# A change to a kernel

A Trainium2 kernel in Tile for eight cores. Each change is traced through the code before it is run; then its result is given, and at the end why.

## The inputs

From the reference program:

~~~python
kernel_name = 'mk_perceiver_d1_seqx_r4_c2b384'
~~~

The reference program's inputs, by name, type and shape, before any split over the cores:

~~~text
x: bfloat16 [32, 32, 256]
ctx_1024: bfloat16 [32, 257, 256]
L0_xattn_Wq: bfloat16 [256, 256]
L0_xattn_bq: bfloat16 [256]
L0_xattn_Wk: bfloat16 [256, 256]
L0_xattn_bk: bfloat16 [256]
L0_xattn_Wv: bfloat16 [256, 256]
L0_xattn_bv: bfloat16 [256]
L0_attn_Wq: bfloat16 [256, 1024]
L0_attn_Wk: bfloat16 [256, 1024]
L0_attn_Wv: bfloat16 [256, 1024]
L0_attn_Wo: bfloat16 [1024, 256]
L0_attn_W_feat: bfloat16 [64, 128]
L0_ffn_w1: bfloat16 [1024, 256]
L0_ffn_w2: bfloat16 [256, 1024]
~~~

## The kernel

This version passes the check below.

~~~python
from concourse import bass, mybir
from concourse.masks import make_identity
from concourse.kernels.custom_comms.mesh import tile_mesh_allgather_device
ACT = mybir.ActivationFunctionType
ALU = mybir.AluOpType
AX = mybir.AxisListType
BF = mybir.dt.bfloat16
I16 = mybir.dt.int16
F32 = mybir.dt.float32
GROUPS = [list(range(8))]
def input_shard_spec():
    core = ("core_a", "core_b", "hbm")
    return {"x": (core, None, None), "ctx_1024": (core, None, None),
            "L0_ffn_w1": (core, None), "L0_ffn_w2": (None, core)}
UNSCALED = 3
SCHEDULE = (
    "MB 3 | PW | P0 4 | LR | P1 2 | XR | XM | P2 5 | E1 D | P3 0 | E0 D | S1 A | V0 1 | E3 A | S0 D | L1 "
    "6 3 | VE0 A | S3 D | L0 2 4 | Xb1 | E2 D | L3 0 1 | Xa1 | S2 D | q0 3 | Xb0 | Aa1 5 | q1 | Ab1 | Xa0 "
    "| q2 | L2 6 3 | K1 | q3 | q4 D | Xb3 | q6 D | N1 4 | q5 D | Xa2 | Aa0 5 | Ya1 | Ab0 | q8 | V1 2 | "
    "Yb1 | Xa3 | K0 | Yc1 | Xb2 | N0 1 | Aa3 6 | Ya0 | Ab3 | VE1 A | Aa2 5 | Yb0 | Ab2 | K3 | T1 | K2 | "
    "N3 0 | Yc0 | Z1 A | N2 3 | Ya3 | T0 | Ya2 | W1 | Yb3 | Yb2 | Z0 A | Yc3 | GT | Yc2 | T3 | Z3 D | T2 "
    "| W0 | Z2 D | W3 | W2 "
)
def kernel(tc, ins, outs):
    nc = tc.nc
    x, ctx = ins["x"], ins["ctx_1024"]
    out = outs[0]
    with tc.sbuf_pool(name="w", bufs=1) as wp, tc.sbuf_pool(name="work", bufs=2) as sp, \
            tc.sbuf_pool(name="grp", bufs=4) as gp, tc.psum_pool(name="ps", bufs=1) as pp:
        def load(eng, name, shape, src):
            t = wp.tile(shape, BF, name=name)
            eng.dma_start(out=t[:], in_=src)
            return t
        def rows(ap):
            return ap.rearrange("(c p) d -> p c d", p=128)
        def small(name, n=1):
            return gp.tile([128, n], F32, name=name)
        def bank(i, shape, dt=F32):
            return pp.tile(shape, dt, name=f"b{i}")
        zero = wp.tile([128, 128], BF, name="zero")
        nc.vector.memset(zero[:], 0.0)
        xt = wp.tile([128, 256], BF, name="xt")
        wqx = wp.tile([128, 2, 256], BF, name="wqx")
        wkx = wp.tile([128, 2, 256], BF, name="wkx")
        wvx = wp.tile([128, 2, 256], BF, name="wvx")
        cx = wp.tile([128, 4, 2, 256], BF, name="cx")
        bq = wp.tile([128, 2, 1], BF, name="bq")
        w2 = wp.tile([128, 2, 128], BF, name="w2")
        ctx_pairs = [ctx[2 * h:2 * h + 2, 0:256, :].rearrange("b (p c) d -> p b (c d)", c=2) for h in range(2)]
        nc.scalar.preload_act_table_set("natural_log_exp_and_others")
        nc.sync.dma_start(out=cx[:, 0:2].rearrange("p b c d -> p b (c d)"), in_=ctx_pairs[0])
        nc.sync.dma_start(out=xt[:], in_=x[:, :, :].rearrange("b s d -> (b s) d"))
        nc.sync.dma_start(out=wqx[:], in_=rows(ins["L0_xattn_Wq"][:, :]))
        nc.sync.dma_start(out=wkx[:], in_=rows(ins["L0_xattn_Wk"][:, :]))
        nc.sync.dma_start(out=bq[:], in_=ins["L0_xattn_bq"][:].rearrange("(c p) -> p c", p=128).unsqueeze(2),
                          allow_slow_non_contiguous=True)
        nc.sync.dma_start(out=cx[:, 2:4].rearrange("p b c d -> p b (c d)"), in_=ctx_pairs[1])
        bv = load(nc.sync, "bv", [128, 256], ins["L0_xattn_bv"][:].partition_broadcast(128))
        w1 = load(nc.sync, "w1", [128, 256], ins["L0_ffn_w1"][:, :])
        nc.sync.dma_start(out=w2[:], in_=rows(ins["L0_ffn_w2"][:, :]))
        nc.sync.dma_start(out=wvx[:], in_=rows(ins["L0_xattn_Wv"][:, :]))
        wq = load(nc.sync, "wq", [128, 2, 1024], rows(ins["L0_attn_Wq"][:, :]))
        wk = load(nc.sync, "wk", [128, 2, 1024], rows(ins["L0_attn_Wk"][:, :]))
        wf = wp.tile([128, 128], BF, name="wf")
        for h in range(2):
            nc.sync.dma_start(out=wf[h * 64:(h + 1) * 64], in_=ins["L0_attn_W_feat"][:, :])
        idb = wp.tile([128, 128], BF, name="idb")
        make_identity(nc, idb[:])
        eps = wp.tile([128, 1], F32, name="eps")
        nc.gpsimd.memset(eps[:, 0:1], 1e-5)
        cl = load(nc.gpsimd, "cl", [4, 256], ctx[:, 256, :])
        mhalf = wp.tile([128, 1], F32, name="mhalf")
        nc.gpsimd.memset(mhalf[:], -0.5)
        idf = wp.tile([128, 128], F32, name="idf")
        make_identity(nc, idf[:])
        cmat = wp.tile([128, 2, 256], BF, name="cmat")
        nc.gpsimd.memset(cmat[:], -1.0 / 256)
        nc.gpsimd.affine_select(out=cmat[:], in_=cmat[:], compare_op=ALU.not_equal, fill=255.0 / 256, base=0,
                                pattern=[[128, 2], [-1, 256]], channel_multiplier=1)
        mcol = wp.tile([128, 1], BF, name="mcol")
        nc.gpsimd.memset(mcol[:], 1.0 / 256)
        blk = wp.tile([128, 4], BF, name="blk")
        nc.gpsimd.memset(blk[:], 1.0)
        nc.gpsimd.affine_select(out=blk[:], in_=blk[:], compare_op=ALU.is_ge, fill=0.0, base=0,
                                pattern=[[-32, 4]], channel_multiplier=1)
        nc.gpsimd.affine_select(out=blk[:], in_=blk[:], compare_op=ALU.is_ge, fill=0.0, base=31,
                                pattern=[[32, 4]], channel_multiplier=-1)
        mask = wp.tile([128, 32], BF, name="mask")
        nc.gpsimd.memset(mask[:], 1.0)
        for b in range(4):
            r = slice(b * 32, b * 32 + 32)
            nc.gpsimd.affine_select(out=mask[r], in_=mask[r], compare_op=ALU.is_ge, fill=0.0, base=0,
                                    pattern=[[1, 32]], channel_multiplier=-1)
        nhalf = wp.tile([128, 128], BF, name="nhalf")
        nc.gpsimd.memset(nhalf[:], -0.5)
        ones = wp.tile([128, 128], F32, name="ones")
        nc.gpsimd.memset(ones[:], 1.0)
        vext = wp.tile([128, 16, 65], BF, name="vext")
        nc.gpsimd.memset(vext[:, :, 64:65], 1.0)
        xpb = wp.tile([128, 256], F32, name="xpb")
        xpm = wp.tile([128, 1], F32, name="xpm")
        bvs = wp.tile([128, 1], F32, name="bvs")
        nxpm = wp.tile([128, 1], F32, name="nxpm")
        xpc = wp.tile([128, 256], F32, name="xpc")
        nc.gpsimd.tensor_tensor(xpb[:], xt[:], bv[:], ALU.add)
        sums = wp.tile([128, 2], F32, name="sums")
        allsums = wp.tile([128, 8, 2], F32, name="allsums")
        wtm = wp.tile([128, 4, 128], BF, name="wtm")
        wta = wp.tile([128, 8, 4, 128], BF, name="wta")
        x1c = wp.tile([128, 256], F32, name="x1c")
        x1m = wp.tile([128, 1], F32, name="x1m")
        x2m = wp.tile([128, 1], F32, name="x2m")
        x2 = wp.tile([128, 256], F32, name="x2")
        every = wp.tile([128, 8, 256], BF, name="every")
        xc3 = wp.tile([128, 257], F32, name="xc3")
        nc.gpsimd.memset(xc3[:, 256:257], 1e-5 * 1e-5 ** 0.5)
        ac, dv = nc.scalar.copy, nc.vector.tensor_copy
        def warm(tile, n, cols=512):
            for _ in range(n):
                nc.tensor.matmul(tile[:, 0:cols], lhsT=zero[:],
                                 rhs=zero[:].unsqueeze(1).to_broadcast([128, cols // 128, 128]), start=True, stop=True)
        def transpose256(src, b, evac):
            pt = bank(b, [128, 2, 128], BF)
            for c in range(2):
                nc.tensor.transpose(pt[:, c], src[:, c * 128:(c + 1) * 128], idb[:])
            dst = sp.tile([128, 2, 128], BF, name="xnt")
            evac(dst[:], pt[:])
            return dst
        def stats(src):
            st = small("st", 6)
            nc.vector.bn_stats(st[:], src)
            mv = small("mv", 2)
            nc.vector.bn_aggr(mv[:], st[:])
            lg = small("lg")
            nc.scalar.activation(lg[:], mv[:, 1:2], ACT.Ln, bias=eps[:])
            rs = small("rs")
            nc.scalar.activation(rs[:], lg[:], ACT.Exp, scale=-0.5)
            xc = sp.tile([128, 256], BF, name="xc")
            nc.vector.tensor_scalar(xc[:], src, mv[:, 0:1], None, ALU.subtract)
            return rs, xc, mv
        def scaled(xc, rs):
            xn = sp.tile([128, 256], BF, name="xn")
            nc.vector.tensor_scalar(xn[:], xc[:], rs[:], None, ALU.mult)
            return xn
        ENGINES = {mybir.EngineType.PE, mybir.EngineType.Activation, mybir.EngineType.DVE}
        with tc.manual_schedule(engines=ENGINES):
            junkp = pp.tile([128, 512], F32, name="pacc")
            warm(junkp, 6)
            rs1, xc1, mv1 = stats(xt[:])
            ctxt = wp.tile([128, 2, 4, 258], BF, name="ctxt")
            def ctx_t(b, i):
                pt = bank(i, [128, 2, 256], BF)
                for c in range(2):
                    for dc in range(2):
                        nc.tensor.transpose(pt[:, dc, c * 128:(c + 1) * 128], cx[:, b, c, dc * 128:(dc + 1) * 128], idb[:])
                return lambda evac: evac(ctxt[:, :, b, 0:256], pt[:])
            ctx_t(0, 3)(ac)
            ctx_t(1, 4)(dv)
            xn = scaled(xc1, rs1)
            mt = wp.tile([128, 2, 256], BF, name="mt")
            for dc in range(2):
                pm = bank(dc, [128, 256])
                for ec in range(2):
                    nc.tensor.matmul(pm[:], lhsT=wqx[:, ec, dc * 128:(dc + 1) * 128], rhs=wkx[:, ec],
                                     start=(ec == 0), stop=(ec == 1))
                ac(mt[:, dc], pm[:])
            xnt = transpose256(xn, 2, dv)
            pb = bank(6, [128, 2])
            for c in range(2):
                for ec in range(2):
                    nc.tensor.matmul(pb[:, c:c + 1], lhsT=wkx[:, ec, c * 128:(c + 1) * 128], rhs=bq[:, ec],
                                     start=(ec == 0), stop=(ec == 1))
            bqk = wp.tile([128, 2], F32, name="bqk")
            dv(bqk[:], pb[:])
            ctx_t(2, 3)(ac)
            ctx_t(3, 4)(dv)
            pq = [bank(5, [128, 128]), bank(0, [128, 128])]
            for c in (1, 0):
                for dc in range(2):
                    nc.tensor.matmul(pq[c][:], lhsT=mt[:, dc, c * 128:(c + 1) * 128], rhs=xnt[:, dc],
                                     start=(dc == 0), stop=(dc == 1))
            pt = bank(2, [128, 2, 4], BF)
            for dc in range(2):
                nc.tensor.transpose(pt[:, dc], cl[:, dc * 128:(dc + 1) * 128], idb[0:4, 0:4])
            qkt = sp.tile([128, 2, 128], BF, name="qkt")
            nc.scalar.activation(qkt[:, 1], pq[1][:], ACT.Identity, bias=bqk[:, 1:2])
            nc.vector.tensor_scalar(qkt[:, 0], pq[0][:], bqk[:, 0:1], None, ALU.add)
            ac(ctxt[:, :, :, 256], pt[:])
            nc.vector.reduce_sum(bvs[:], bv[:], axis=AX.X)
            nc.vector.tensor_scalar(nxpm[:], bvs[:], -1.0 / 256, mv1[:, 0:1], ALU.mult, ALU.subtract)
            ps = bank(1, [128, 257])
            for dc in range(2):
                for b in range(4):
                    nc.tensor.matmul(ps[b * 32:(b + 1) * 32], lhsT=qkt[:, dc, b * 32:(b + 1) * 32],
                                     rhs=ctxt[:, dc, b, 0:257], start=(dc == 0), stop=(dc == 1),
                                     tile_position=(0, b * 32), skip_group_check=True)
            for i, w in enumerate((w1[:], w2[:].rearrange("p a b -> p (a b)"))):
                jw = sp.tile([128, 256], BF, name="junk")
                nc.scalar.activation(jw[:], w, ACT.Abs, accum_out=sums[:, i:i + 1])
            tile_mesh_allgather_device(tc, allsums[:], sums[:], "R p f -> S p R f", replica_groups=GROUPS)
            wo = wp.tile([128, 8, 257], BF, name="wo")
            wos = wp.tile([128, 8, 128], F32, name="wos")
            nc.gpsimd.dma_start(out=wo[:, :, 0:256], in_=rows(ins["L0_attn_Wo"][:, :]))
            wv = load(nc.gpsimd, "wv", [128, 2, 1024], rows(ins["L0_attn_Wv"][:, :]))
            wtr = wp.tile([128, 4, 128], BF, name="wtr")
            ptw = bank(3, [128, 4, 128], BF)
            for c in range(4):
                nc.tensor.transpose(ptw[:, c], w1[:, c * 128:(c + 1) * 128] if c < 2 else w2[:, c - 2], idb[:])
            wvt = wp.tile([128, 2, 257], BF, name="wvt")
            pt = bank(4, [128, 2, 256])
            ptm = bank(2, [128, 2])
            for dc in range(2):
                for ec in range(2):
                    lhsT = wvx[:, ec, dc * 128:(dc + 1) * 128]
                    nc.tensor.matmul(pt[:, dc], lhsT=lhsT, rhs=cmat[:, ec], start=(ec == 0), stop=(ec == 1))
                    nc.tensor.matmul(ptm[:, dc:dc + 1], lhsT=lhsT, rhs=mcol[:], start=(ec == 0), stop=(ec == 1))
            warm(junkp, 1)
            xpcb = wp.tile([128, 256], BF, name="xpcb")
            nmx = small("nmx")
            nc.vector.reduce_max(nmx[:], ps[:], axis=AX.X, negate=True)
            dv(wtr[:], ptw[:])
            nc.vector.tensor_scalar(xpm[:], nxpm[:], -1.0, None, ALU.mult)
            pr = sp.tile([128, 257], BF, name="pr")
            zz = small("zz")
            nc.scalar.activation(pr[:], ps[:], ACT.Exp, bias=nmx[:], accum_out=zz[:])
            prm = sp.tile([128, 4], BF, name="prm")
            nc.vector.tensor_scalar(prm[:], blk[:], pr[:, 256:257], None, ALU.mult)
            pt2 = bank(5, [128, 3, 128], BF)
            for c in range(2):
                nc.tensor.transpose(pt2[:, c], pr[:, c * 128:(c + 1) * 128], idb[:])
            pt3 = bank(6, [128, 128], BF)
            nc.tensor.transpose(pt3[0:4], prm[:], idb[:])
            prt = sp.tile([128, 3, 128], BF, name="prt")
            rz = small("rz")
            nc.vector.reciprocal(rz[:], zz[:])
            pot = [bank(1, [128, 128]), bank(0, [128, 128])]
            pz = bank(3, [128, 128])
            nc.tensor.matmul(pz[:], lhsT=rz[:].to_broadcast([128, 128]), rhs=idf[:], start=True, stop=True)
            dv(prt[:, 0:2], pt2[:, 0:2])
            rzt = wp.tile([128, 128], F32, name="rzt")
            dv(rzt[:], pz[:])
            ac(wvt[:, :, 0:256], pt[:])
            ac(wvt[:, :, 256], ptm[:])
            ac(prt[0:4, 2], pt3[0:4])
            nc.scalar.activation(xpcb[:], xpb[:], ACT.Identity, bias=nxpm[:])
            yt = sp.tile([128, 2, 128], BF, name="yt")
            for dc in range(2):
                py = bank(2 + 3 * dc, [128, 128])
                for c in range(2):
                    for b in range(4):
                        nc.tensor.matmul(py[:, b * 32:(b + 1) * 32], lhsT=cx[:, b, c, dc * 128:(dc + 1) * 128],
                                         rhs=prt[:, c, b * 32:(b + 1) * 32], start=(c == 0 and b == 0),
                                         stop=False, skip_group_check=True)
                nc.tensor.matmul(py[:], lhsT=cl[:, dc * 128:(dc + 1) * 128], rhs=prt[0:4, 2], start=False,
                                 stop=True, skip_group_check=True)
                nc.vector.tensor_tensor(yt[:, dc], py[:], rzt[:], ALU.mult)
            for ec in range(2):
                nc.tensor.matmul(pot[ec][:], lhsT=xpcb[:, ec * 128:(ec + 1) * 128], rhs=idb[:], start=True, stop=False)
            for dc in range(2):
                for ec in range(2):
                    nc.tensor.matmul(pot[ec][:], lhsT=wvt[:, dc, ec * 128:(ec + 1) * 128], rhs=yt[:, dc], start=False,
                                     stop=(dc == 1))
            po = bank(6, [128, 257])
            for dc in range(2):
                nc.tensor.matmul(po[:], lhsT=yt[:, dc], rhs=wvt[:, dc], start=(dc == 0), stop=(dc == 1))
            warm(junkp, 1)
            xct = sp.tile([128, 2, 128], BF, name="xct")
            xsq = sp.tile([128, 2, 128], BF, name="xsq")
            dv(xct[:, 0], pot[0][:])
            ac(xct[:, 1], pot[1][:])
            nc.vector.tensor_tensor(xsq[:, 0], xct[:, 0], xct[:, 0], ALU.mult)
            nc.scalar.activation(xsq[:, 1], pot[1][:], ACT.Square)
            x1r = wp.tile([128, 256], F32, name="x1r")
            ac(x1r[:], po[:, 0:256])
            nc.scalar.activation(xpc[:], xpb[:], ACT.Identity, bias=nxpm[:])
            tot, sw, ri, swd = (wp.tile([128, 2], F32, name=n) for n in ("tot", "sw", "ri", "swd"))
            wi = wp.tile([128, 4, 128], I16, name="wi")
            lgt = wp.tile([128, 128], F32, name="lgt")
            rst = wp.tile([128, 128], F32, name="rst")
            xnt2 = wp.tile([128, 2, 128], BF, name="xnt2")
            pacc_bank = pp.tile([128, 512], F32, name="pacc")
            pacc, pacc2 = pacc_bank[:, 0:257], pacc_bank[:, 384:512]
            G = [dict() for _ in range(4)]
            pvs, q, wdone = {}, {}, []
            def op_R(name, s):
                if name == "MB" and s:
                    q["mb"] = s
                elif name == "MB":
                    s = q.pop("mb")
                    q["pm"] = bank(s[0], [128, 128])
                    for ec in range(2):
                        nc.tensor.matmul(q["pm"][:], lhsT=nhalf[:], rhs=xsq[:, ec], start=(ec == 0), stop=(ec == 1))
                elif name == "LR":
                    nc.scalar.activation(lgt[:], q["pm"][:], ACT.Ln, scale=-2.0 / 256, bias=eps[:])
                elif name == "PW":
                    nc.gpsimd.tensor_tensor(wos[:], wo[:, :, 0:128], wo[:, :, 128:256], ALU.add)
                    for n in (64, 32, 16, 8, 4, 2, 1):
                        nc.gpsimd.tensor_tensor(wos[:, :, 0:n], wos[:, :, 0:n], wos[:, :, n:2 * n], ALU.add)
                    nc.gpsimd.tensor_scalar(wo[:, :, 256], wos[:, :, 0], 1.0 / 256, None, ALU.mult)
                    nc.gpsimd.tensor_tensor(x1c[:], x1r[:], xpc[:], ALU.add)
                elif name == "XR":
                    nc.scalar.activation(rst[:], lgt[:], ACT.Exp, scale=-0.5)
                    nc.scalar.activation(x1m[:], po[:, 256:257], ACT.Identity, bias=xpm[:])
                else:
                    nc.vector.tensor_tensor(xnt2[:], xct[:], rst[:].unsqueeze(1).to_broadcast([128, 2, 128]), ALU.mult)
            def op_P(g, s, d):
                d["pqk"] = bank(s[0], [128, 2, 2, 128])
                for a, w in ((0, wq), (1, wk)):
                    for c in range(2):
                        cc = 2 * g + c
                        for dc in range(2):
                            nc.tensor.matmul(d["pqk"][:, a, c], lhsT=w[:, dc, cc * 128:(cc + 1) * 128],
                                             rhs=(xct if g < UNSCALED else xnt2)[:, dc], start=(dc == 0),
                                             stop=(dc == 1))
                    if "mb" in q:
                        op_R("MB", [])
            def op_E(g, s, d, eng):
                d["qk"] = gp.tile([128, 2, 2, 128], BF, name="qk")
                if g < UNSCALED:
                    nc.vector.tensor_tensor(d["qk"][:].rearrange("p a c t -> p (a c) t"),
                                            d["pqk"][:].rearrange("p a c t -> p (a c) t"),
                                            rst[:].unsqueeze(1).to_broadcast([128, 4, 128]), ALU.mult)
                else:
                    (dv if eng == "D" else ac)(d["qk"][:], d["pqk"][:])
            def op_S(g, s, d, eng):
                d["sq"] = gp.tile([128, 2, 2, 128], BF, name="sq")
                if eng == "A":
                    nc.scalar.activation(d["sq"][:], d["qk"][:], ACT.Square)
                else:
                    (nc.vector if eng == "D" else nc.gpsimd).tensor_tensor(d["sq"][:], d["qk"][:], d["qk"][:], ALU.mult)
            def op_L(g, s, d):
                d["pl"] = [bank(i, [128, 2, 2, 128]) for i in s]
                for w, name in ((wf, "qk"), (nhalf, "sq")):
                    for p in range(2):
                        r = slice(p * 64, p * 64 + 64)
                        nc.tensor.matmul(d["pl"][p][:], lhsT=w[r], rhs=d[name][r], start=(name == "qk"),
                                         stop=(name == "sq"))
            def op_X(g, s, d, p):
                d["ft", p] = gp.tile([128, 2, 2, 128], BF, name=f"ft{p}")
                nc.scalar.activation(d["ft", p][:], d["pl"][p][:], ACT.Exp)
            def op_A(g, s, d, p):
                if s:
                    d["pa"] = bank(s[0], [128, 4, 32])
                for c in range(2):
                    for b in range(4):
                        r = slice(b * 32, b * 32 + 32)
                        nc.tensor.matmul(d["pa"][r, c * 2 + p], lhsT=d["ft", p][:, 1, c, r], rhs=d["ft", p][:, 0, c, r],
                                         start=True, stop=True, tile_position=(0, b * 32), skip_group_check=True)
            def op_K(g, s, d):
                d["am"] = gp.tile([128, 4, 32], BF, name="am")
                nc.vector.tensor_tensor(d["am"][:], d["pa"][:], mask[:].unsqueeze(1).to_broadcast([128, 4, 32]), ALU.mult)
            def op_N(g, s, d):
                pn = bank(s[0], [128, 512])
                d["pn"] = pn[:, 0:260].rearrange("p (h e) -> p h e", h=4)
                d["pt"] = pn[:, 260:388].bitcast(BF).rearrange("p (c t) -> p c t", c=2)
                for h in range(4):
                    for b in range(4):
                        r = slice(b * 32, b * 32 + 32)
                        nc.tensor.matmul(d["pn"][r, h], lhsT=d["am"][r, h], rhs=vext[r, g * 4 + h], start=True,
                                         stop=True, tile_position=(b * 32, b * 32), skip_group_check=True)
            def op_Y(g, s, d, part):
                if part == 0:
                    d["dn"] = small("dn", 4)
                    nc.vector.tensor_scalar(d["dn"][:], d["pn"][:, :, 64], 128e-6, None, ALU.add)
                elif part == 1:
                    d["rd"] = small("rd", 4)
                    nc.vector.reciprocal(d["rd"][:], d["dn"][:])
                else:
                    d["y2"] = gp.tile([128, 4, 64], BF, name="y2")
                    nc.vector.tensor_tensor(d["y2"][:], d["pn"][:, :, 0:64],
                                            d["rd"][:].unsqueeze(2).to_broadcast([128, 4, 64]), ALU.mult)
            def op_T(g, s, d):
                for c in range(2):
                    nc.tensor.transpose(d["pt"][:, c], d["y2"][:, 2 * c:2 * c + 2], idb[:])
            def op_Z(g, s, d, eng):
                d["y2t"] = gp.tile([128, 2, 128], BF, name="y2t")
                (dv if eng == "D" else ac)(d["y2t"][:], d["pt"][:])
            def op_W(g, s, d):
                for c in range(2):
                    nc.tensor.matmul(pacc[:], lhsT=d["y2t"][:, c], rhs=wo[:, g * 2 + c],
                                     start=(not wdone and c == 0), stop=(len(wdone) == 3 and c == 1))
                wdone.append(g)
            def op_V(v, s):
                pvs[v] = bank(s[0], [128, 512])
                for dc in range(2):
                    nc.tensor.matmul(pvs[v][:], lhsT=xnt2[:, dc], rhs=wv[:, dc, v * 512:(v + 1) * 512],
                                     start=(dc == 0), stop=(dc == 1))
            def op_VE(v, eng):
                (dv if eng == "D" else ac)(vext[:, v * 8:(v + 1) * 8, 0:64], pvs[v][:].rearrange("p (h e) -> p h e", h=8))
            def op_q(i, s, eng):
                if i == 0:
                    q["psum"] = bank(s[0], [128, 2, 8])
                    nc.tensor.matmul(q["psum"][:], lhsT=ones[:], rhs=allsums[:].rearrange("p r w -> p w r"), start=True,
                                     stop=True)
                elif i == 1:
                    nc.vector.reduce_sum(tot[:], q["psum"][:], axis=AX.X)
                elif i == 2:
                    nc.vector.tensor_scalar(sw[:], tot[:], 1.0 / 262144, 1e-5, ALU.mult, ALU.max)
                elif i == 3:
                    nc.vector.reciprocal(ri[:], sw[:])
                elif i == 4:
                    nc.vector.tensor_scalar(swd[:], sw[:], 1.0 / 127, None, ALU.mult)
                elif i in (5, 6):
                    k = 2 * (i - 5)
                    nc.vector.tensor_scalar(wi[:, k:k + 2], wtr[:, k:k + 2], ri[:, i - 5:i - 4], None, ALU.mult)
                else:
                    nc.vector.tensor_scalar(wtm[:], wi[:], -1.0, 1.0, ALU.max, ALU.min)
            for item in SCHEDULE.split("|"):
                name, *slots = item.split()
                eng = slots.pop() if slots and not slots[-1].isdigit() else None
                slots = [int(i) for i in slots]
                g = int(name[-1]) if name[-1].isdigit() else 0
                if name == "F":
                    warm(pacc2, 2 * slots[0], 128)
                elif name == "GT":
                    nc.scalar.preload_act_table(ACT.Gelu)
                elif name in ("MB", "LR", "XR", "XM", "PW"):
                    op_R(name, slots)
                elif name[0] == "q":
                    op_q(g, slots, nc.gpsimd if eng == "P" else nc.vector)
                elif name[:2] == "VE":
                    op_VE(g, eng)
                elif name[0] == "V":
                    op_V(g, slots)
                elif name[0] in "ESZ":
                    {"E": op_E, "S": op_S, "Z": op_Z}[name[0]](g, slots, G[g], eng)
                elif name[0] in "XAY":
                    {"X": op_X, "A": op_A, "Y": op_Y}[name[0]](g, slots, G[g], "abc".index(name[1]))
                else:
                    {"P": op_P, "L": op_L, "K": op_K, "N": op_N, "T": op_T, "W": op_W}[name[0]](g, slots, G[g])
            nc.vector.scalar_tensor_tensor(xc3[:, 0:256], pacc[:, 0:256], pacc[:, 256:257], x1c[:], ALU.subtract,
                                           ALU.add)
            tile_mesh_allgather_device(tc, wta[:].rearrange("p r a b -> p r (a b)"), wtm[:].rearrange("p a b -> p (a b)"),
                                       "R p f -> S p R f", replica_groups=GROUPS)
            junkf = bank(6, [128, 512])
            warm(junkf, 3)
            am1 = small("am1")
            nc.vector.tensor_reduce(am1[:], xc3[:], axis=AX.X, op=ALU.max, apply_absolute_value=True)
            junk = sp.tile([128, 256], BF, name="junk")
            ssq = small("ssq")
            nc.scalar.activation(junk[:], xc3[:, 0:256], ACT.Square, scale=1.0 / 16, accum_out=ssq[:])
            rs3 = small("rs")
            nc.gpsimd.tensor_tensor(ssq[:], ssq[:], eps[:], ALU.add)
            nc.gpsimd.tensor_tensor(rs3[:], ssq[:], mhalf[:], ALU.pow)
            nc.scalar.activation(x2m[:], pacc[:, 256:257], ACT.Identity, bias=x1m[:])
            nc.scalar.activation(x2[:], xc3[:, 0:256], ACT.Identity, bias=x2m[:])
            k1 = small("k1")
            nc.vector.reciprocal(k1[:], am1[:])
            ai = sp.tile([128, 2, 128], I16, name="ai")
            at = sp.tile([128, 2, 128], BF, name="at")
            pts = []
            for c in range(2):
                nc.vector.tensor_scalar(ai[:, c], xc3[:, c * 128:(c + 1) * 128], k1[:], 127.0, ALU.mult, ALU.mult)
                pts.append(bank(4 * c, [128, 128], BF))
                nc.tensor.transpose(pts[c][:], ai[:, c].bitcast(BF), idb[:])
            for c in range(2):
                nc.vector.tensor_scalar(at[:, c], pts[c][:].bitcast(I16), -128.0, 127.0, ALU.max, ALU.min)
            g1 = small("g1")
            nc.vector.tensor_scalar(g1[:], am1[:], rs3[:], swd[:, 0:1], ALU.mult, ALU.mult)
            ge = sp.tile([128, 1024], BF, name="ge")
            am2 = gp.tile([128, 4], F32, name="am2")
            nc.gpsimd.memset(am2[:, 3:4], 1e-5)
            for v, (lo, hi_) in enumerate(((0, 2), (2, 5), (5, 8))):
                cols = slice(lo * 128, hi_ * 128)
                ph = bank(1 + v, [128, hi_ - lo, 128])
                for ic in range(2):
                    nc.tensor.matmul(ph[:], lhsT=at[:, ic], rhs=wta[:, lo:hi_, ic], start=(ic == 0), stop=(ic == 1))
                nc.scalar.activation(ge[:, cols], ph[:].rearrange("p a b -> p (a b)"), ACT.Gelu, scale=g1[:])
                nc.vector.tensor_reduce(am2[:, v:v + 1], ge[:, cols], axis=AX.X, op=ALU.max, apply_absolute_value=True)
            warm(junkf, 6)
            amh = small("amh")
            nc.vector.tensor_reduce(amh[:], am2[:], axis=AX.X, op=ALU.max)
            k2 = small("k2")
            nc.vector.reciprocal(k2[:], amh[:])
            hi = sp.tile([128, 8, 128], I16, name="hi")
            ht = sp.tile([128, 8, 128], BF, name="ht")
            po = bank(0, [128, 256])
            pts = []
            def quant(lo, hi_):
                nc.vector.tensor_scalar(hi[:, lo:hi_].rearrange("p a b -> p (a b)"), ge[:, lo * 128:hi_ * 128], k2[:],
                                        127.0, ALU.mult, ALU.mult)
                for ic in range(lo, hi_):
                    if ic % 2 == 0:
                        pts.append(bank((4, 5, 1, 2)[ic // 2], [128, 2, 128], BF))
                    nc.tensor.transpose(pts[ic // 2][:, ic % 2], hi[:, ic].bitcast(BF), idb[:])
            quant(0, 2)
            quant(2, 4)
            quant(4, 8)
            for v in range(4):
                r = slice(v * 2, v * 2 + 2)
                nc.vector.tensor_scalar(ht[:, r], pts[v][:].bitcast(I16), -128.0, 127.0, ALU.max, ALU.min)
                for ic in range(v * 2, v * 2 + 2):
                    nc.tensor.matmul(po[:], lhsT=ht[:, ic], rhs=wta[:, ic, 2:4], start=(ic == 0), stop=(ic == 7))
            osc = small("osc")
            nc.vector.tensor_scalar(osc[:], amh[:], swd[:, 1:2], None, ALU.mult)
            fin = sp.tile([128, 256], BF, name="fin")
            nc.vector.scalar_tensor_tensor(fin[:], po[:], osc[:], x2[:], ALU.mult, ALU.add)
        pieces = [slice(b * 32, b * 32 + 32) for b in range(4)]
        with tc.collective(replica_groups=GROUPS, shared_outs=[every[:]], sems=4) as cc:
            incs = [cc.remote_dma_broadcast_einops(every[r], fin[r], remote_sem=sem, repeat="R p f -> S p R f")
                    for r, sem in zip(pieces, cc.sems)]
            for r, sem, inc in zip(pieces, cc.sems, incs):
                cc.wait_inc(sem, inc, acquire=[every[r]])
        rows_out = out[:, :, :].rearrange("(r b) s d -> b s r d", r=8)
        for b, r in enumerate(pieces):
            (nc.scalar if b % 2 else nc.sync).dma_start(out=rows_out[b], in_=every[r])
~~~

## The check

Each version is built for the chip and then run in the instruction-level simulator with its race detector on. The run must end, and the outputs must be finite and agree with the reference within bounds. A version can fail by a data race, a semaphore race, a deadlock, NaN or inf, wrong values, a read of memory that it has not written, or a refusal by the build. The simulator fills memory that was never written with NaN and refuses most reads of bytes that still belong to an earlier tile. Tile gives a tile its slot at its first write; tiles of one tag take their slots in the order in which the code first writes them, while other ready work may be reordered; a deadlock over slots is found when the kernel is built.

## Change 1, to the kernel above

~~~diff
--- before.py
+++ after.py
@@ -272,7 +272,6 @@
             nc.scalar.activation(xsq[:, 1], pot[1][:], ACT.Square)
             x1r = wp.tile([128, 256], F32, name="x1r")
             ac(x1r[:], po[:, 0:256])
-            nc.scalar.activation(xpc[:], xpb[:], ACT.Identity, bias=nxpm[:])
             tot, sw, ri, swd = (wp.tile([128, 2], F32, name=n) for n in ("tot", "sw", "ri", "swd"))
             wi = wp.tile([128, 4, 128], I16, name="wi")
             lgt = wp.tile([128, 128], F32, name="lgt")
@@ -297,10 +296,11 @@
                     for n in (64, 32, 16, 8, 4, 2, 1):
                         nc.gpsimd.tensor_tensor(wos[:, :, 0:n], wos[:, :, 0:n], wos[:, :, n:2 * n], ALU.add)
                     nc.gpsimd.tensor_scalar(wo[:, :, 256], wos[:, :, 0], 1.0 / 256, None, ALU.mult)
-                    nc.gpsimd.tensor_tensor(x1c[:], x1r[:], xpc[:], ALU.add)
                 elif name == "XR":
                     nc.scalar.activation(rst[:], lgt[:], ACT.Exp, scale=-0.5)
                     nc.scalar.activation(x1m[:], po[:, 256:257], ACT.Identity, bias=xpm[:])
+                    nc.scalar.activation(xpc[:], xpb[:], ACT.Identity, bias=nxpm[:])
+                    nc.gpsimd.tensor_tensor(x1c[:], x1r[:], xpc[:], ALU.add)
                 else:
                     nc.vector.tensor_tensor(xnt2[:], xct[:], rst[:].unsqueeze(1).to_broadcast([128, 2, 128]), ALU.mult)
             def op_P(g, s, d):
~~~

### Trace

1. The diff, hunk by hunk.
   - Hunk 1 removes `nc.scalar.activation(xpc[:], xpb[:], ACT.Identity, bias=nxpm[:])` after `ac(x1r[:], po[:, 0:256])`. It touches ScalarE, `xpc`, `xpb` and `nxpm`.
   - Hunk 2a removes the GpSimd add `x1c = x1r + xpc` from the `PW` branch of `op_R`.
   - Hunk 2b puts both lines at the end of the `XR` branch, after `rst` and `x1m`. No shape, tag, bank or explicit semaphore changes.

2. How often does `XR` run? `SCHEDULE` opens "MB 3 | PW | P0 4 | LR | P1 2 | XR | XM | P2 5 | E1 D". The dispatcher sends `XR` to `op_R(name, slots)` with an empty list, and the name occurs once in the string. `xpc` and `x1c` are therefore each written once, as before. In `op_R`, the "MB" tests fail, then `LR`, then `PW`, and `elif name == "XR"` takes the call. `XM` falls to `else`, which does not contain the new lines.

3. Is any reader of `xpc` left before its new writer? Its uses are the tile() call, the activation and the add. `PW` no longer names it: that branch keeps the `wos` halving adds and the `wo[:, :, 256]` scale. The only reader is the add directly after the new activation, so no read of unwritten bytes arises from it.

4. Who reads `x1c`? Only `nc.vector.scalar_tensor_tensor(xc3[:, 0:256], pacc[:, 0:256], pacc[:, 256:257], x1c[:], ...)`, after the whole item loop. The last items are "W3 | W2", so the write at `XR` is traced well before it, and the dependency from Pool to VectorE is recorded.

5. Inputs at the new place. `xpb` is written once by GpSimd as `xt + bv`. `nxpm` is written once by VectorE from `bvs` and `mv1`. `x1r` comes from `ac(x1r[:], po[:, 0:256])`, still ahead of the loop. Could any be overwritten between old place and new? They are `wp` tiles with their own names and bufs=1, and no later line writes them. `mv1` is a `gp` tile, but its value is already in `nxpm`.

6. The name `po` inside the branch: `po = bank(0, [128, 256])` rebinds the local much later, after the loop. At `XR` it is still the bank 6 tile. The existing `x1m` line reads column 256 there, and the new lines read SBUF alone. Bank 6 is next written at "L1 6 3", after `XR`, so the release order stays the same.

7. Operand rules. The activation has an SBUF source, an SBUF destination and a [128, 1] bias, the same instruction as before. The GpSimd add has three [128, 256] F32 SBUF operands, hence no PSUM reach by Pool. Is Identity in the active table? It runs between `Exp` for `rst` and the `Exp` of `Xb1`. The ScalarE notes in the Trainium skill put cheap filler functions into every set, and the adjacent `x1m` line already uses Identity here. `GT` changes the table only much later.

8. Can the move close a cycle? `ENGINES` names PE, Activation and DVE, so ScalarE's order is as written: `rst`, `x1m`, `xpc`, then `Xb1` onward. `xpc` waits only on `xpb` (Pool, early) and `nxpm` (DVE, early). The Pool add waits on `xpc` and `x1r`. Does ScalarE between `LR` and `XR` wait on Pool work behind that add? `lgt` needs `q["pm"]`, made by PE from `nhalf` and `xsq`. `x1m` needs `po` and `xpm`. None waits on the add. `W` items need `wo[:, :, 256]`, produced by the `PW` Pool ops, now traced ahead of the add.

9. The second all-gather: it follows the STT in the code, and `wtm` comes from VectorE (the `q` items). If Pool issues its part behind the add, the add still finishes once ScalarE passes `XR`, which needs nothing from that gather. The first gather is traced before both places, and its data is read at `q0`, after `XR`; the add does not read `allsums`.

10. Slot placement. `xpc` and `x1c` get their slots at first write, now slightly later. Each is the only tile of its tag, so neither waits for a predecessor. Total bytes are unchanged.

11. Values. The arithmetic is identical: `xpb + nxpm`, then plus `x1r`. ScalarE to Pool on `xpc` and Pool to DVE on `x1c` are tile accesses for which Tile emits the semaphores, and no unsynchronised access remains.

12. Weighing. The riskiest new access is the Pool read of `xpc` right behind its ScalarE write, closed by the tracked write in the line directly above. The other risk, `x1c` being late, is closed by the STT standing after the loop. The forecast is a pass.

Verdict before the run: it passes the check (chance of passing: 96 in 100).

### Result

The version passed the check.

## Why change 1 passed

A near version read memory that it had not written, or went out of bounds:

~~~text
concourse.bass_interp.WorkerFailure: Worker process crashed during simulation: 3 (exit code 1), 5 (exit code 1)
Worker 3 raised RuntimeError: Attempt to read data for sbuf tensor xpc_178 (id: 35) accessed memory that's uninitialized
(The other workers' errors are in this exception's `raised`, and on stderr.)
~~~

From that version to this one:

~~~diff
--- before.py
+++ after.py
@@ -297,9 +297,9 @@
                         nc.gpsimd.tensor_tensor(wos[:, :, 0:n], wos[:, :, 0:n], wos[:, :, n:2 * n], ALU.add)
                     nc.gpsimd.tensor_scalar(wo[:, :, 256], wos[:, :, 0], 1.0 / 256, None, ALU.mult)
-                    nc.gpsimd.tensor_tensor(x1c[:], x1r[:], xpc[:], ALU.add)
                 elif name == "XR":
                     nc.scalar.activation(rst[:], lgt[:], ACT.Exp, scale=-0.5)
                     nc.scalar.activation(x1m[:], po[:, 256:257], ACT.Identity, bias=xpm[:])
                     nc.scalar.activation(xpc[:], xpb[:], ACT.Identity, bias=nxpm[:])
+                    nc.gpsimd.tensor_tensor(x1c[:], x1r[:], xpc[:], ALU.add)
                 else:
                     nc.vector.tensor_tensor(xnt2[:], xct[:], rst[:].unsqueeze(1).to_broadcast([128, 2, 128]), ALU.mult)
~~~

The move could most easily have broken the order in which `xpc` is written and read. `SCHEDULE` opens "MB 3 | PW | P0 4 | LR | P1 2 | XR", so `op_R` traces the `PW` branch before the `XR` branch. In this version the activation that writes `xpc` stands in the `XR` branch, and `nc.gpsimd.tensor_tensor(x1c[:], x1r[:], xpc[:], ALU.add)` stands directly after it. Tile sees the write first and makes the Pool read wait for ScalarE.

The near version differs only in leaving that add in `PW`. The read was then traced before any write of `xpc`, so there was no earlier write to depend on. Its message names the tile: "sbuf tensor xpc_178 ... accessed memory that's uninitialized". In the kernel before the change the add also stood in `PW`. It was safe there because the activation was traced before the item loop.

The rest also holds. `x1r`, `xpb` and `nxpm` are written before the loop and not rewritten, and the only reader of `x1c` is the `scalar_tensor_tensor` after the loop. The deciding rule, that a read depends only on writes traced earlier, comes from Tile's tracking of accesses in code order, and the near run's message agrees with it. The pass says nothing about a chip; not run there.

The trace in hindsight. The forecast was right. Step 3 decided it: `PW` no longer names `xpc`, and the only reader follows the writer.

Step 8 is false in "`rst`, `x1m`, `xpc`, then `Xb1` onward". ScalarE's next items after `XR` are `S1 A`, `E3 A` and `VE0 A`, and only then `Xb1`. None of them waits on the moved add, so the conclusion stands.

The result settles the doubt about a cycle through Pool and the gathers in steps 8 and 9: the version built and ran to its end. No step rested on left-out lines that decide the case.

To carry over. When a write is moved into a branch that a schedule string dispatches, find each reader's item in that string and check that it is traced after the write's item; where no other write of the tile is traced ahead of it, a reader left in an earlier item reads bytes that the tile has not written.
